# A change to a kernel

A Trainium2 kernel in raw Bass for eight cores. Each change is traced through the code before it is run; then its result is given, and at the end why.

## The inputs

From the reference program:

~~~python
kernel_name = 'mk_recurrent_d1_jaxref_1024_ae3cca'
def setup_inputs(seed: int = 0):
    np.random.seed(seed)
    _w = jnp.asarray
    def _L0_attn_setup():
        import jax, jax.numpy as jnp
        import numpy as np
        B_SZ, L, H, P = (4, 4096, 1024, 1024)
        R_MIN, R_MAX, MAX_PHASE = (0.0, 1.0, 6.28)
        key = jax.random.key(seed)
        ks = jax.random.split(key, 8)
        inputs = jax.random.normal(ks[0], (B_SZ, L, H), dtype=jnp.float32)
        u1 = jax.random.uniform(ks[1], (P,))
        nu = -0.5 * jnp.log(u1 * (R_MAX ** 2 - R_MIN ** 2) + R_MIN ** 2)
        nu_log = jnp.log(nu)
        u2 = jax.random.uniform(ks[2], (P,))
        theta_log = jnp.log(MAX_PHASE * u2)
        B_re = jax.random.normal(ks[3], (P, H)) * jnp.sqrt(0.5 / P)
        B_im = jax.random.normal(ks[4], (P, H)) * jnp.sqrt(0.5 / P)
        C_re = jax.random.normal(ks[5], (H, P)) * jnp.sqrt(1.0 / H)
        C_im = jax.random.normal(ks[6], (H, P)) * jnp.sqrt(1.0 / H)
        D = jax.random.normal(ks[7], (H,))
        diag_lambda = jnp.exp(-jnp.exp(nu_log) + 1j * jnp.exp(theta_log))
        gamma_log = jnp.log(jnp.sqrt(1.0 - jnp.abs(diag_lambda) ** 2))
        return {'inputs': inputs, 'nu_log': nu_log.astype(jnp.float32), 'theta_log': theta_log.astype(jnp.float32), 'B_re': B_re.astype(jnp.float32), 'B_im': B_im.astype(jnp.float32), 'C_re': C_re.astype(jnp.float32), 'C_im': C_im.astype(jnp.float32), 'D': D.astype(jnp.float32), 'gamma_log': gamma_log.astype(jnp.float32)}
    _L0_attn_in = _L0_attn_setup()
    def _L0_ffn_setup():
        import jax, jax.numpy as jnp
        import numpy as np
        HIDDEN = 1024
        INTER = 4096
        key = jax.random.key(seed)
        k1, k2, k3, k4, k5 = jax.random.split(key, 5)
        hidden_states = jax.random.normal(k1, (4, 2048, HIDDEN), dtype=jnp.float32)
        W1 = jax.random.normal(k2, (HIDDEN, INTER), dtype=jnp.float32) * (1.0 / np.sqrt(HIDDEN))
        b1 = jax.random.normal(k3, (INTER,), dtype=jnp.float32) * 0.02
        W2 = jax.random.normal(k4, (INTER, HIDDEN), dtype=jnp.float32) * (1.0 / np.sqrt(INTER))
        b2 = jax.random.normal(k5, (HIDDEN,), dtype=jnp.float32) * 0.02
        return {'hidden_states': hidden_states, 'W1': W1, 'b1': b1, 'W2': W2, 'b2': b2}
    _L0_ffn_in = _L0_ffn_setup()
    _d = {
        "L0_attn_inputs": _L0_attn_in["inputs"],
        "L0_attn_nu_log": _L0_attn_in["nu_log"],
        "L0_attn_theta_log": _L0_attn_in["theta_log"],
        "L0_attn_B_re": _L0_attn_in["B_re"],
        "L0_attn_B_im": _L0_attn_in["B_im"],
        "L0_attn_C_re": _L0_attn_in["C_re"],
        "L0_attn_C_im": _L0_attn_in["C_im"],
        "L0_attn_D": _L0_attn_in["D"],
        "L0_attn_gamma_log": _L0_attn_in["gamma_log"],
        "L0_ffn_W1": _L0_ffn_in["W1"],
        "L0_ffn_b1": _L0_ffn_in["b1"],
        "L0_ffn_W2": _L0_ffn_in["W2"],
        "L0_ffn_b2": _L0_ffn_in["b2"],
    }
    _x0 = _d["L0_attn_inputs"]
    _d["L0_attn_inputs"] = jax.random.normal(jax.random.fold_in(jax.random.key(seed), 1), (8, 8192, 1024), dtype=_x0.dtype)
    del _x0
    return _d
~~~

## The kernel

This version passes the check below. Parts that the changes do not touch are left out, as marked.

~~~python
import numpy as np
from contextlib import ExitStack
import concourse.bass as bass
import concourse.mybir as mybir
from concourse.bass_utils import run_bass_kernel_spmd
F32 = mybir.dt.float32
BF16 = mybir.dt.bfloat16
AF = mybir.ActivationFunctionType
ALU = mybir.AluOpType
H = 1024
I = 4096
T = 8192
N = 512
# ... lines 14 to 16 left out
TB = N // 128
EPS = 1e-5
# ... lines 19 to 21 left out
K0 = 2
ORDER = []
for _i in range(4):
    ORDER += [("B", _i), ("W1", 2 * _i), ("W1", 2 * _i + 1)]
FIRST = (ORDER + [("W2", _i) for _i in range(4)] + [("C", 0), ("C", 1)]
         + [("W2", _i) for _i in range(4, 8)] + [("C", 2), ("C", 3)])
NCH = len(FIRST)
PLACE = {c: i for i, c in enumerate(FIRST)}
# ... lines 30 to 36 stand in the diff
N_ALL = len(STEPS)
INDEX = {c: n for n, c in enumerate(STEPS)}
SLOTS = 6
GATE_SLOT = 6
SLOT, BEFORE = [], []
_free, _last = [0, 1, 2, GATE_SLOT], {}
for _n in range(N_ALL):
    if _n == N_COPY:
# ... lines 45 to 51 stand in the diff
    BEFORE.append(_last.get(_s))
    _last[_s] = _n
CASTS, LOADS, KEEPS, ORIGS = [], [], [], []
for _n in range(N_ALL):
    _b = BEFORE[_n]
    _c, _l, _k, _o = (CASTS[_b], LOADS[_b], KEEPS[_b], ORIGS[_b]) if _b is not None else (0, 0, 0, 0)
    CASTS.append(_c + (_n < NCH))
# ... lines 59 to 65 stand in the diff
OUTS = [(0, 0, 0), (0, 0, 1), (1, 1, 0), (1, 1, 1), (1, 0, 0), (1, 0, 1), (0, 1, 0), (0, 1, 1)]
P0, P1, P2, P3 = (4, 5), (6, 7), (0, 1), (2, 3)
OUT_BANK = [P0[0], P0[1], P2[0], P2[1], P3[0], P3[1], P1[0], P1[1]]
def build_program():
    nc = bass.Bass("TRN2", target_bir_lowering=False)
    x_d = nc.dram_tensor("x", [T, H], F32, kind="ExternalInput")
# ... lines 72 to 75 left out
    out_d = nc.dram_tensor("out", [T, H], F32, kind="ExternalOutput")
# ... lines 77 to 81 left out
    def sem(name):
        return es.enter_context(nc.semaphore(name))
# ... lines 84 to 92 left out
    xt = [sb(f"xt{i}", [128, TB * H], F32) for i in range(2)]
# ... lines 94 to 104 left out
    lnp = sb("lnp", [128, 16], F32)
    lnf = sb("lnf", [128, 16], F32)
    gmv = sb("gmv", [128, 8], F32)
    ident = sb("ident", [128, 128], BF16)
    vv = [vx[:, 2 * i * N:2 * (i + 1) * N] for i in range(4)]
    xn = vx
# ... lines 111 to 114 left out
    slots = ring + [gg.bitcast(BF16)]
    xT_of = [xT, ring[3]]
    xsr_of = [xsr, ring[4]]
    xsi_of = [xsi, ring[5]]
    xn_first = [vx, ring[4]]
    PS = es.enter_context(nc.psum_tensor("PS", [128, 4096], F32))
    def bk(b, n=1):
        return PS[:, b * 512:(b + n) * 512]
    d_par = sem("d_par")
    d_rows = sem("d_rows")
    d_x0 = [sem(f"d_x0_{i}") for i in range(TB)]
    d_x = [sem(f"d_x{i}") for i in range(2)]
    d_cast = [sem(f"d_cast{i}") for i in range(SLOTS + 1)]
    d_w = [sem(f"d_w{i}") for i in range(SLOTS)]
    d_keep = [sem(f"d_keep{i}") for i in range(SLOTS + 1)]
    d_sum = [sem(f"d_sum{i}") for i in range(SLOTS)]
# ... lines 131 to 136 stand in the diff
    t_p2 = sem("t_p2")
    t_w2 = sem("t_w2")
# ... lines 139 to 145 left out
    a_vv = sem("a_vv")
    a_h1 = sem("a_h1")
    a_sqrt = sem("a_sqrt")
    a_norm = sem("a_norm")
# ... lines 150 to 156 left out
    v_eps = sem("v_eps")
    v_ln = sem("v_ln")
# ... lines 159 to 162 left out
    v_out = sem("v_out")
    v_m5 = sem("v_m5")
    v_s = sem("v_s")
    v_piece = sem("v_piece")
# ... lines 167 to 170 left out
    c512 = ab[:, 16:24]
    sdp = ab[:, 32:48]
# ... lines 173 to 179 stand in the diff
    def xt_half(k, h):
        return bass.AP(xt[k % 2], h * 512, [[TB * H, 128], [H, TB], [1, 512]])
    def consumed(n):
# ... lines 183 to 189 stand in the diff
                return (t_p2, 4 * (i // 4) + i % 4 + 1) if i % 4 < 3 else (t_w2, 2 * i + 2)
            return (t_p2, 2 * i + 4) if i % 2 == 0 else (t_c, 4 * i + 4)
        kk = k - K0
        if kind == "B":
            return t_bu, 8 * k + 2 * i + 2
# ... lines 195 to 204 left out
    def landed(n):
        if n < NCH:
            return d_cast[SLOT[n]], 16 * CASTS[n]
        return d_w[SLOT[n]], 16 * LOADS[n]
    def kept(n):
        if n >= N_COPY:
# ... lines 211 to 217 stand in the diff
        if kind == "W2":
# ... lines 219 to 222 left out
    def blocks_in(n, loc, count):
        at, step = block_place(*STEPS[n][1:])
        return bass.AP(wt_d.ap().tensor, at + loc * step, [[4096, 128], [step, count], [1, 1024]])
# ... lines 226 to 233 left out
    def piece_rows(t, j):
        g, s, tb = j // 8, (j % 8) // 4, j % 4
        return bass.AP(t.ap().tensor, (s * N + tb * 128) * H + g * 256,
                       [[H, 128], [512, 2], [1, 256]])
    def piece_tile(j):
        if j in (4, 5):
            return yy[:, (j - 4) * 512:(j - 3) * 512]
        if j < 8:
            return vxf[:, (j % 6) * 512:(j % 6 + 1) * 512]
        return xt[1][:, (j - 8) * 512:(j - 7) * 512]
    def halves(ap):
        return ap.rearrange("p (a b) -> p a b", a=2)
    def ended(k, bank):
        if k < K0:
            return 8 + bank + 1
# ... lines 249 to 255 stand in the diff
                if BEFORE[n] < NCH:
                    eng.wait_ge(*kept(BEFORE[n]))
        def keep(n):
            eng.wait_ge(*landed(n))
# ... lines 260 to 272 stand in the diff
            if kind in ("V2", "VC"):
                src, made_of = fast_source(kind, i)
                for c in made_of:
                    eng.wait_ge(*kept(INDEX[(0,) + c]))
            else:
                src = copy_of((kind, i))
                eng.wait_ge(*kept(INDEX[(0, kind, i)]))
            eng.dma_start(ring[SLOT[n]][:, :], src).then_inc(d_w[SLOT[n]], 16)
        for tb in range(TB):
            eng.dma_start(xt[0][:, tb * H:(tb + 1) * H],
                          bass.AP(x_d.ap().tensor, tb * 128 * H, [[H, 128], [1, H]])
                          ).then_inc(d_x0[tb], 16)
# ... lines 285 to 311 stand in the diff
                eng.dma_start(out_rows(k - 1, 0), xt_half(k - 1, 0)).then_inc(d_out[0], 16)
            if c == 7 and k > K0:
                eng.wait_ge(v_out, 8 * k)
                eng.dma_start(out_rows(k - 1, 1), xt_half(k - 1, 1)).then_inc(d_out[1], 16)
# ... lines 316 to 322 stand in the diff
                eng.dma_start(xt[(k + 1) % 2][:, :], x_rows(k + 1)
                              ).then_inc(d_x[(k + 1) % 2], 16)
        k = NSTEP - 1
        for j, (b, h, q) in enumerate(OUTS):
            tb = 2 * b + q
            eng.wait_ge(v_out, 8 * k + j + 1)
            eng.dma_start(bass.AP(out_d.ap().tensor, (k * N + tb * 128) * H + h * 512,
                                  [[H, 128], [1, 512]]),
                          xt[k % 2][:, tb * H + h * 512:tb * H + (h + 1) * 512]
                          ).then_inc(d_out[h], 16)
        eng.wait_ge(d_rows, 32)
# ... lines 334 to 340 stand in the diff
                eng.wait_ge(t_w1, 64)
            if BEFORE[n] is not None:
                eng.wait_ge(*consumed(BEFORE[n]))
                eng.wait_ge(*kept(BEFORE[n]))
            eng.dma_start(slots[SLOT[n]][:, :],
# ... lines 346 to 381 stand in the diff
            eng.wait_ge(*landed(n))
            return slots[SLOT[n]]
        def transposes(k, c):
            b = xT_bank(k, c)
            src = xn_first[k] if k < K0 else xn
            if k >= K0:
                if c >= 2:
                    eng.wait_ge(a_xT, 8 * k + c - 1)
                else:
                    eng.wait_ge(v_c, ended(k - 1, b))
# ... lines 392 to 398 stand in the diff
                                  ident[:, :], start=True, stop=True)
            inst.then_inc(t_xT, 1)
        def bu_first():
            w = chunk(0, "B", 0)
            for c in range(4):
                transposes(0, c)
            for kc in range(CH):
                eng.wait_ge(a_xT, kc + 1)
                for comp in range(2):
                    inst = eng.matmul(bk(comp), w[:, comp * 1024 + kc * 128:
# ... lines 409 to 413 left out
            inst.then_inc(t_bu, 1)
        def bu_of(w, mi, p, right):
            for comp in range(2):
                for kc in range(CH):
                    o = mi * 2048 + comp * 1024 + kc * 128
                    inst = eng.matmul(bk(2 * (p % 2) + comp), w[:, o:o + 128],
                                      right[:, kc * N:(kc + 1) * N],
                                      start=(kc == 0), stop=(kc == CH - 1))
            inst.then_inc(t_bu, 1)
        def h1_of(w, ml, p, right):
            for kc in range(CH):
                o = ml * 1024 + kc * 128
                inst = eng.matmul(bk(4 + p % 4), w[:, o:o + 128],
                                  right[:, kc * N:(kc + 1) * N],
# ... lines 428 to 441 stand in the diff
                eng.wait_ge(a_h1, p - 3)
# ... lines 443 to 456 stand in the diff
            bu_pair(0, 1)
# ... lines 458 to 464 stand in the diff
                    for s in range(2):
                        for ml in range(4):
                            w1_pair(s, ch, ml)
            eng.wait_ge(a_vv, 16)
            eng.wait_ge(a_h1, 64)
# ... lines 470 to 472 left out
        def w2_pair(g):
            for q in range(4):
                w = chunk(0, "W2", 4 * g + q)
                for s in range(2):
                    for tb in range(TB):
                        b = 4 * s + tb
                        if q == 0 and g == 1:
# ... lines 480 to 486 stand in the diff
                if q < 3:
                    inst.then_inc(t_p2, 1)
        def cx_pair(g):
            if g == 0:
                eng.wait_ge(v_xs, 16)
            for q in range(2):
                w = chunk(0, "C", 2 * g + q)
                for s in range(2):
                    for tb in range(TB):
                        b = 4 * s + tb
                        if q == 0:
                            eng.wait_ge(v_f, 8 * g + b + 1)
# ... lines 499 to 505 stand in the diff
                            inst.then_inc(t_c, 1)
                        if (g, q, s) == (1, 1, 1):
                            if tb == 0:
                                eng.wait_ge(a_norm, TB * (K0 + 1))
                            transposes(K0, 2 * tb)
                            transposes(K0, 2 * tb + 1)
                if q == 0:
                    inst.then_inc(t_p2, 1)
        def bu(k, i):
            w = chunk(k, "B", i)
            for mi in range(2):
                m = 2 * i + mi
                if m >= 2:
                    eng.wait_ge(a_vv, 8 * k + m - 1)
# ... lines 520 to 522 left out
        def w1(k, i):
            w = chunk(k, "W1", i)
            for ml in range(4):
                mi = 4 * i + ml
                if mi >= 4:
                    eng.wait_ge(a_h1, 32 * k + mi - 3)
                else:
                    eng.wait_ge(v_c, ended(k - 1, 4 + mi))
# ... lines 531 to 537 left out
        def w2_fast(k):
            kk = k - K0
            def block(p, q, half, w, left, bank, start):
                for jl in range(8):
                    inst = eng.matmul(bk(bank), left(8 * half + jl, q),
# ... lines 543 to 545 left out
                if half == 0 and q == 1:
                    inst.then_inc(t_vc, 1)
                return inst
            for half in range(2):
                w = chunk(k, "V2", 2 * M1 + half)
                for q in range(2):
                    eng.wait_ge(a_h1, 32 * k + 29 + q)
                    inst = block(M1, q, half, w, lambda j, q: a11(h1, 0, j, q), P0[q], True)
                    if half == 1:
                        inst.then_inc(t_m1, 1)
            for half in range(2):
                w = chunk(k, "V2", 2 * M2 + half)
                for q in range(2):
                    eng.wait_ge(a_h1, 32 * (k + 1))
                    eng.wait_ge(a_cp, 12 * kk + q + 1)
                    inst = block(M2, q, half, w, lambda j, q: a11(h1, 16, j, q), P0[q], False)
                    if half == 1:
                        inst.then_inc(t_w2, 1)
            for half in range(2):
                w = chunk(k, "V2", 2 * M5 + half)
                for q in range(2):
                    eng.wait_ge(v_s, 16 * kk + q + 1)
                    eng.wait_ge(a_vv, 8 * (k + 1))
                    inst = block(M5, q, half, w, lambda j, q: xT[:, q * 2048 + j * 128:
                                                                 q * 2048 + j * 128 + 128],
                                 P3[q], True)
                    if half == 1:
                        inst.then_inc(t_m5, 1)
            for half in range(2):
                w = chunk(k, "V2", 2 * M6 + half)
                for q in range(2):
                    eng.wait_ge(v_s, 16 * kk + 4 + q + 1)
                    inst = block(M6, q, half, w, lambda j, q: a11(h1, 0, j, q), P1[q], False)
                    if half == 1:
                        inst.then_inc(t_m6, 1)
            for half in range(2):
                w = chunk(k, "V2", 2 * M7 + half)
                for q in range(2):
                    eng.wait_ge(a_cp, 12 * kk + 2 + q + 1)
                    inst = block(M7, q, half, w, lambda j, q: a21(h1, 0, j, q), P2[q], False)
                    if half == 1:
                        inst.then_inc(t_w2, 1)
            for half in range(2):
                w = chunk(k, "V2", 2 * M4 + half)
                for q in range(2):
                    eng.wait_ge(a_cp, 12 * kk + 4 + q + 1)
                    inst = block(M4, q, half, w, lambda j, q: a21(h1, 16, j, q), P3[q], False)
                    if half == 1:
                        inst.then_inc(t_w2, 1)
            for half in range(2):
                w = chunk(k, "V2", 2 * M3 + half)
                for q in range(2):
                    eng.wait_ge(v_s, 16 * kk + 6 + q + 1)
                    inst = block(M3, q, half, w, lambda j, q: a11(h1, 16, j, q), P1[q], False)
                    if half == 1:
                        inst.then_inc(t_w2, 1)
        def c_fast(k):
            kk = k - K0
            def block(q, w, left, bank, start):
                for j in range(CH):
                    inst = eng.matmul(bk(bank), left(j, q), columns(w, j),
# ... lines 607 to 609 left out
            def next_tokens(c):
                if k + 1 < NSTEP:
                    if c == 0:
                        eng.wait_ge(a_norm, TB * (k + 2))
# ... lines 614 to 652 left out
        eng.wait_ge(a_norm, TB)
# ... lines 654 to 677 left out
    def gg_fast(j):
# ... lines 679 to 681 left out
        return bass.AP(h1f, (8 * (1 - b) + 4 * q) * 256, [[8192, 128], [256, 4], [1, 128]])
    def m5_view(q):
        return bass.AP(h1f, (24 + 4 * q) * 256 + 128, [[8192, 128], [256, 4], [1, 128]])
    def quarters(ap):
# ... lines 686 to 697 stand in the diff
                    eng.wait_ge(d_op[j], 16)
            for tb in range(TB):
                o = 8 * (k % 2) + tb
# ... lines 701 to 718 stand in the diff
            if k == K0 and c == 0:
                eng.wait_ge(v_out, 8)
            if k > K0 and c == 0:
                eng.wait_ge(v_f, 8 * k)
            dst = xT_of[k] if k < K0 else xT
            eng.activation(dst[:, c * N:(c + 1) * N], bk(xT_bank(k, c)), AF.Identity
                           ).then_inc(a_xT, 1)
        def evict_vv(k, m):
            eng.wait_ge(t_bu, 8 * k + m + 1)
            if 8 * k + m >= 4:
                eng.wait_ge(v_u, 8 * k + m - 3)
            eng.activation(vv[m % 4], bk(2 * (m % 2), 2), AF.Identity,
                           scale=gam_t[:, m:m + 1]).then_inc(a_vv, 1)
        def evict_h1(k, mi):
            eng.wait_ge(t_w1, 32 * k + mi + 1)
            if k == K0 and mi == 16:
                eng.wait_ge(v_out, 16)
            if k > K0 and mi in (0, 4, 8, 12):
                eng.wait_ge(v_out, 8 * (k - 1) + {0: 3, 4: 4, 8: 7, 12: 8}[mi])
            eng.activation(h1[:, mi * N:(mi + 1) * N], bk(4 + mi % 4), AF.Relu,
                           bias=b1[:, mi:mi + 1]).then_inc(a_h1, 1)
        def evict_pair_vv(p):
            m = FIRST_BU[p][1]
            eng.wait_ge(t_bu, p + 1)
            if p >= 4:
                eng.wait_ge(v_u, p - 3)
            eng.activation(vv[p % 4], bk(2 * (p % 2), 2), AF.Identity,
                           scale=gam_t[:, m:m + 1]).then_inc(a_vv, 1)
        def evict_pair_h1(p):
            s, mi = FIRST_H1[p]
            eng.wait_ge(t_w1, p + 1)
            if s == 1:
                eng.wait_ge(a_norm, 2 * TB)
# ... lines 752 to 757 stand in the diff
            elif j < 6:
                eng.wait_ge(v_xs, 16)
            elif j < 8:
                eng.wait_ge(d_op[j - 6], 16)
            else:
                eng.wait_ge(t_w2, 16)
            eng.dma_start(halves(piece_tile(j)), piece_rows(x_d, j)).then_inc(d_xp[j % 8], 16)
# ... lines 765 to 768 left out
        def skip_pair(j):
            p = 8 * ((j % 8) // 4) + j % 4
            if j == 0:
                eng.wait_ge(v_xs, 16)
            if j >= 4:
                eng.wait_ge(v_out, j - 3)
            eng.wait_ge(d_xp[j % 8], 16 * (j // 8 + 1))
            eng.activation(pq[:, (j % 4) * 512:(j % 4 + 1) * 512], piece_tile(j), AF.Identity,
                           scale=lnf[:, p:p + 1], bias=lnf[:, p + 4:p + 5]).then_inc(a_d, 1)
        def first_pass():
            for c in range(CH):
# ... lines 780 to 817 stand in the diff
                gate_pair(j)
            for j in range(8, 16):
                load_piece(j)
            for j in range(8, 13):
                skip_pair(j)
# ... lines 823 to 829 left out
        def copy(src, dst):
            eng.activation(bk(dst), bk(src), AF.Identity).then_inc(a_cp, 1)
# ... lines 832 to 835 left out
        def skip_norm(k, j):
# ... lines 837 to 842 left out
            else:
                eng.wait_ge(v_out, 8 * k + j - 4 + 1)
# ... lines 845 to 847 left out
        def w2_fast(k):
            kk = k - K0
            eng.wait_ge(a_h1, 32 * (k + 1))
# ... lines 851 to 857 left out
            eng.wait_ge(a_vv, 8 * (k + 1))
# ... lines 859 to 873 left out
        def c_fast(k):
# ... lines 875 to 883 left out
            for q in range(2):
                eng.wait_ge(t_m5, 4 * kk + 2 + q + 1)
                eng.activation(m5_view(q), quarters(bk(P3[q])), AF.Identity).then_inc(a_m5, 1)
# ... lines 887 to 904 left out
        eng.wait_ge(a_tab, 1)
# ... lines 906 to 919 stand in the diff
        first_pass()
        for k in range(K0, NSTEP):
            for i in range(4):
                evict_vv(k, 2 * i)
                evict_vv(k, 2 * i + 1)
                for ml in range(8):
# ... lines 926 to 928 left out
    def vector_program(eng):
        count = {}
        def mark(inst, sem_=v_seq):
            count[sem_.name] = count.get(sem_.name, 0) + 1
            inst.then_inc(sem_, 1)
            return sem_, count[sem_.name]
        def view(t, off, dims):
            return bass.AP(t, off, dims)
        def mv(tb):
            return gmv[:, 2 * tb:2 * tb + 2]
        def ln_stats(k):
            eng.wait_ge(*x_landed(k))
            for tb in range(TB):
                for j in range(2):
                    done = mark(eng.bn_stats(st[:, tb * 12 + 6 * j:tb * 12 + 6 * j + 6],
                                             xt[k % 2][:, tb * H + 512 * j:tb * H + 512 * j + 512]))
            o = 8 * (k % 2)
            eng.wait_ge(*done)
# ... lines 947 to 978 stand in the diff
            rnd = tiny8[:, :]
            eng.wait_ge(a_tab, 4)
            t = mark(eng.tensor_scalar(rnd, th, 1.0 / TWO_PI, None, ALU.mult))
            eng.wait_ge(*t)
            t = mark(eng.tensor_scalar(rnd, rnd, RND_M, -RND_M, ALU.add, ALU.add))
# ... lines 984 to 1037 left out
        def state(m, p, xr, xi):
# ... lines 1039 to 1046 left out
            eng.wait_ge(a_vv, p + 1)
# ... lines 1048 to 1061 left out
            e_s = view(yy, 2 * N - 1, [[2 * N, 128], [-N, 2]])
            t = mark(eng.tensor_tensor(tiny[:, :], e_s, sdp[:, 2 * m:2 * m + 2], ALU.mult))
            q = mark(eng.tensor_tensor(p1, y3, cc, ALU.mult))
            eng.wait_ge(*t)
            mark(eng.scalar_tensor_tensor(carry[:, 2 * m:2 * m + 2], e, c512[:, m:m + 1], tiny[:, :],
# ... lines 1067 to 1073 stand in the diff
            mark(eng.tensor_tensor(xr[:, m * N:(m + 1) * N], P1[:, 0:N], P2[:, 0:N], ALU.subtract))
            t = mark(eng.scalar_tensor_tensor(xi[:, m * N:(m + 1) * N], P1[:, N:], -1.0, P2[:, N:],
                                              ALU.mult, ALU.subtract), v_xs)
# ... lines 1077 to 1079 left out
        def skip_pair(j):
            d = pq[:, (j % 4) * 512:(j % 4 + 1) * 512]
            if j == 0:
                eng.wait_ge(d_rows, 32)
            eng.wait_ge(a_d, j + 1)
            t = mark(eng.tensor_tensor(halves(d), halves(d), row_half(d_rep, j), ALU.mult))
            eng.wait_ge(*t)
        def gate_pair(j):
            if j == 0:
                eng.wait_ge(*kept(max(n for n in range(NCH) if SLOT[n] == GATE_SLOT)))
# ... lines 1090 to 1092 left out
        def combine_pair(j):
# ... lines 1094 to 1096 left out
            t = mark(eng.tensor_tensor(d, d, bk(j % 8), ALU.add), v_c)
            eng.wait_ge(*t)
            eng.wait_ge(a_g, j + 1)
            t = mark(eng.tensor_tensor(d, d, gate_tile(j), ALU.mult))
            eng.wait_ge(*t)
# ... lines 1102 to 1108 stand in the diff
            eng.wait_ge(*t)
            t = mark(eng.tensor_tensor(b12, b22, b12, ALU.subtract))
            eng.wait_ge(*t)
            t = mark(eng.tensor_tensor(b22, b22, b11, ALU.subtract))
            eng.wait_ge(*t)
            mark(eng.tensor_tensor(b21, b21, b22, ALU.subtract), v_piece)
        def tiles(t, row, off, n):
            return view(t, off, [[row, 128], [N, n], [1, 128]])
        def h_sums_early(k):
            eng.wait_ge(a_h1, 32 * (k + 1))
# ... lines 1119 to 1190 left out
        def combine_fast(k, j):
# ... lines 1192 to 1205 left out
            t = mark(eng.tensor_tensor(quarters(d), quarters(d), gate_view(j), ALU.mult))
            eng.wait_ge(*t)
            t = mark(eng.tensor_tensor(x, x, d, ALU.add), v_out)
            eng.wait_ge(*t)
        def gate_view(j):
# ... lines 1211 to 1228 stand in the diff
            sums(16)
            for j in range(4):
                combine_pair(j)
                skip_pair(j + 4)
# ... lines 1233 to 1252 left out
        def step_end_fast(k):
# ... lines 1254 to 1287 left out
            combine_fast(k, 6)
# ... lines 1289 to 1303 stand in the diff
            for m in range(CH):
# ... lines 1305 to 1314 left out
def lay_out(B_re, B_im, C_re, C_im, W1, W2):
# ... lines 1316 to 1324 stand in the diff
           L0_attn_B_im, L0_attn_C_re, L0_attn_C_im, L0_attn_D,
           L0_attn_gamma_log, L0_ffn_W1, L0_ffn_b1, L0_ffn_W2, L0_ffn_b2):
    def f32(a):
        return np.ascontiguousarray(np.asarray(a, dtype=np.float32))
    x = f32(L0_attn_inputs)
    columns = [f32(a).reshape(-1, 128).T for a in
# ... lines 1331 to 1345 left out
~~~

## The check

Each version is built for the chip and then run in the instruction-level simulator with its race detector on. The run must end, and the outputs must be finite and agree with the reference within bounds. A version can fail by a data race, a semaphore race, a deadlock, NaN or inf, wrong values, a read of memory that it has not written, or a refusal by the build. The simulator fills memory that was never written with NaN and refuses most reads of bytes that still belong to an earlier tile. The race detector takes semaphore waits and drains, with what follows from them, as order. Queue order serves between TensorE's matmuls and transposes, except in the row-tile case below; on another engine it does not order a compute instruction's write after an earlier compute instruction's read, whatever the distance. It also counts as data races, when nothing orders them, two engines on one PSUM bank and 32-partition quadrant, reads included; two matmuls from different row tiles of one tiling mode into one bank and quadrant; and two Pool instructions in which different Q7 cores both read or both write the same 16 partitions, the cores being counted from each operand's start partition. A wait on an engine's compute instruction covers its earlier compute instructions. Most reads of SBUF or PSUM bytes last written under another tensor's name are refused, padding included.

## Change 1, to the kernel above

~~~diff
--- before.py
+++ after.py
@@ -30,7 +30,7 @@
 N_COPY = len(ORDER)
 PRODUCTS = ["b11", "b21", "t1", "t2", "t3", "t4", "b22"]
 M1, M2, M5, M6, M7, M4, M3 = range(7)
-LOC = {"b11": 0, "b21": 1, "b22": 2, "t1": 3, "t4": 4, "t3": 5, "t2": 6}
+LOC = {"b11": 0, "b21": 1, "b22": 2, "t1": 3, "t4": 4, "t2": 5, "t3": 6}
 FAST_ORDER = ORDER + [("V2", _i) for _i in range(14)] + [("VC", _i) for _i in range(7)]
 STEPS = [(0, kind, i) for kind, i in FIRST] + [(k, kind, i) for k in range(K0, NSTEP)
                                                for kind, i in FAST_ORDER]
@@ -45,7 +45,7 @@
         _free.remove(GATE_SLOT)
         _free.append(3)
     if _n == NCH:
-        _free += [4, 5]
+        _free[3:3] = [4, 5]
     _s = _free.pop(0)
     _free.append(_s)
     SLOT.append(_s)
@@ -59,7 +59,8 @@
     LOADS.append(_l + (_n >= NCH))
     KEEPS.append(_k + (_n < N_COPY))
     ORIGS.append(_o + (N_COPY <= _n < NCH))
-FIRST_BU = [(s, 2 * i + mi) for i in range(4) for s in range(2) for mi in range(2)]
+FIRST_BU = ([(s, m) for s in range(2) for m in range(4)]
+            + [(s, 2 * i + mi) for i in range(2, 4) for s in range(2) for mi in range(2)])
 FIRST_W1 = ([(0, 0), (0, 1), (1, 0), (1, 1)]
             + [(s, ch) for ch in range(2, 8) for s in range(2)])
 FIRST_H1 = [(s, 4 * ch + ml) for s, ch in FIRST_W1 for ml in range(4)]
@@ -131,6 +132,8 @@
     d_orig = [sem(f"d_orig{i}") for i in range(SLOTS)]
     d_xp = [sem(f"d_xp{i}") for i in range(8)]
     d_op = [sem(f"d_op{i}") for i in range(8)]
+    d_x1 = [sem(f"d_x1_{i}") for i in range(TB)]
+    d_oq = [sem(f"d_oq{i}") for i in range(8)]
     d_out = [sem(f"d_out{i}") for i in range(2)]
     t_bu = sem("t_bu")
     t_w1 = sem("t_w1")
@@ -173,7 +176,7 @@
     def x_rows(k):
         return bass.AP(x_d.ap().tensor, k * N * H, [[H, 128], [128 * H, TB], [1, H]])
     def x_landed(k):
-        return d_x[k % 2], 16 * ((k + 1) // 2)
+        return d_x[k % 2], 16 * (k // 2)
     def out_rows(k, h):
         return bass.AP(out_d.ap().tensor, k * N * H + h * 512,
                        [[H, 128], [128 * H, TB], [1, 512]])
@@ -183,7 +186,7 @@
         k, kind, i = STEPS[n]
         if n < NCH:
             if kind == "B":
-                return t_bu, 4 * i + 4
+                return t_bu, 6 + 2 * i if i < 2 else 4 * i + 4
             if kind == "W1":
                 return t_w1, 12 + 4 * i if i < 2 else 8 * i + 8
             if kind == "W2":
@@ -211,7 +214,7 @@
             return d_sum[SLOT[n]], 16 * ORIGS[n]
         return d_keep[SLOT[n]], 16 * KEEPS[n]
     def orig_kept(n):
-        return d_orig[SLOT[n]], 32 * ORIGS[n]
+        return d_orig[SLOT[n]], 16 * ORIGS[n]
     def copy_of(c):
         return bass.AP(wb_d.ap().tensor, PLACE[c] * 128 * 4096, [[4096, 128], [1, 4096]])
     def block_place(kind, i):
@@ -249,7 +252,7 @@
         return 8 * k + OUT_BANK.index(bank) + 1
     def sync_program(eng):
         def slot_free(n):
-            if n == NCH + 4:
+            if n == NCH + 3:
                 eng.wait_ge(t_c, 16)
             if BEFORE[n] is not None:
                 eng.wait_ge(*consumed(BEFORE[n]))
@@ -260,13 +263,12 @@
             eng.dma_start(copy_of(STEPS[n][1:]), slots[SLOT[n]][:, :]).then_inc(d_keep[SLOT[n]], 16)
         def keep_blocks(n):
             eng.wait_ge(*landed(n))
-            eng.dma_start(blocks_in(n, 0, 2), slots[SLOT[n]][:, 0:2048].rearrange(
-                "p (a b) -> p a b", a=2)).then_inc(d_orig[SLOT[n]], 16)
-            eng.dma_start(blocks_in(n, 2, 1), slots[SLOT[n]][:, 3072:4096].rearrange(
-                "p (a b) -> p a b", a=1)).then_inc(d_orig[SLOT[n]], 16)
-        def store_piece(j):
-            eng.wait_ge(v_out, j + 1)
-            eng.dma_start(piece_rows(out_d, j), halves(piece_tile(j))).then_inc(d_op[j % 8], 16)
+            eng.dma_start(blocks_in(n, 0, 3), slots[SLOT[n]][:, 0:3072].rearrange(
+                "p (a b) -> p a b", a=3)).then_inc(d_orig[SLOT[n]], 16)
+        def keep_sums(n):
+            eng.wait_ge(v_piece, n - N_COPY + 1)
+            eng.dma_start(blocks_in(n, 3, 4), slots[SLOT[n]][:, :].rearrange(
+                "p (a b) -> p a b", a=4)).then_inc(d_sum[SLOT[n]], 16)
         def load(n):
             k, kind, i = STEPS[n]
             slot_free(n)
@@ -285,27 +287,42 @@
             if tb == 0:
                 eng.dma_start(par[:, :], par_d.ap()).then_inc(d_par, 16)
         eng.wait_ge(*landed(0))
-        eng.dma_start(xt[1][:, :], x_rows(1)).then_inc(d_x[1], 16)
-        eng.wait_ge(d_x[1], 16)
+        for tb in range(TB):
+            eng.dma_start(xt[1][:, tb * H:(tb + 1) * H],
+                          bass.AP(x_d.ap().tensor, (N + tb * 128) * H, [[H, 128], [1, H]])
+                          ).then_inc(d_x1[tb], 16)
+        eng.wait_ge(*landed(3))
         for n in range(N_COPY):
             keep(n)
-        for n in range(N_COPY, 19):
+        for n in range(N_COPY, N_COPY + 4):
             keep_blocks(n)
-        for j in range(8):
-            store_piece(j)
-        keep_blocks(19)
-        keep_blocks(20)
+        keep_sums(12)
+        keep_sums(13)
+        keep_blocks(16)
+        keep_sums(14)
+        keep_blocks(17)
+        for n in (15, 16, 17):
+            keep_sums(n)
+            keep_blocks(n + 3)
+        keep_sums(18)
         eng.wait_ge(t_p2, 6)
         eng.dma_start(xt[0][:, :], x_rows(2)).then_inc(d_x[0], 16)
         keep_blocks(21)
+        keep_sums(19)
         keep_blocks(22)
+        keep_sums(20)
         keep_blocks(23)
-        for n in range(NCH, N_ALL):
+        keep_sums(21)
+        load(24)
+        load(25)
+        keep_sums(22)
+        load(26)
+        load(27)
+        load(28)
+        keep_sums(23)
+        for n in range(NCH + 5, N_ALL):
             k, kind, i = STEPS[n]
             c = n - INDEX[(k, "B", 0)]
-            if n == NCH + 2:
-                for j in range(8, 16):
-                    store_piece(j)
             load(n)
             if c == 6 and k > K0:
                 eng.wait_ge(v_out, 8 * (k - 1) + 6)
@@ -316,7 +333,7 @@
             if c == 9 and k < NSTEP - 1:
                 if k == K0:
                     for j in range(8):
-                        eng.wait_ge(d_op[j], 32)
+                        eng.wait_ge(d_oq[j], 16)
                 else:
                     for h in range(2):
                         eng.wait_ge(d_out[h], 16 * (k - K0))
@@ -334,7 +351,8 @@
         for h in range(2):
             eng.wait_ge(d_out[h], 16 * (NSTEP - 1 - K0 + TB))
         for j in range(8):
-            eng.wait_ge(d_op[j], 32)
+            eng.wait_ge(d_op[j], 16)
+            eng.wait_ge(d_oq[j], 16)
     def gpsimd_program(eng):
         def cast(n):
             if n == N_COPY + 3:
@@ -346,36 +364,34 @@
                           bass.AP(w_d.ap().tensor, PLACE[STEPS[n][1:]] * 128 * 4096,
                                   [[4096, 128], [1, 4096]])
                           ).then_inc(d_cast[SLOT[n]], 16)
-        def keep_sums(n):
-            eng.wait_ge(v_piece, n - N_COPY + 1)
-            eng.dma_start(blocks_in(n, 3, 4), slots[SLOT[n]][:, :].rearrange(
-                "p (a b) -> p a b", a=4)).then_inc(d_sum[SLOT[n]], 16)
+        def store_piece(j):
+            eng.wait_ge(v_out, j + 1)
+            eng.dma_start(piece_rows(out_d, j), halves(piece_tile(j))).then_inc(d_oq[j % 8], 16)
         eng.memset(pq[:, 0:128], 1.0).then_inc(p_id, 1)
         eng.wait_ge(p_id, 1)
         eng.affine_select(pq[:, 128:256], pq[:, 0:128], [[1, 128]], ALU.is_equal, 0.0,
                           base=0, channel_multiplier=-1).then_inc(p_id, 1)
         eng.wait_ge(d_x0[1], 16)
-        for n in range(16):
-            if n == 2:
-                eng.wait_ge(d_x[1], 16)
+        for n in range(NCH):
+            if n == 3:
+                eng.wait_ge(d_x1[TB - 1], 16)
             cast(n)
             if n == 8:
                 for dst, src in ((d_rep, dv_d), (b2_rep, b2_d)):
                     eng.dma_start(dst[:, :], bass.AP(src.ap().tensor, 0, [[0, 128], [1, H]])
                                   ).then_inc(d_rows, 16)
-        for n in range(12, 20):
-            keep_sums(n)
-            cast(n + 4)
-        for n in range(20, 24):
-            keep_sums(n)
+        for j in range(8, 16):
+            store_piece(j)
     def xT_bank(k, c):
         if k > K0:
             return P0[c % 2]
         if k == K0:
             return P2[c % 2]
-        return c % 4 + (4 if k == 0 else 0)
+        return c % 4 + 4
     def columns(w, j):
         return bass.AP(w, j * 256, [[4096, 128], [2048, 2], [1, 256]])
+    def first_columns(w, j):
+        return bass.AP(w, j * 256, [[4096, 128], [3072 if j < 4 else 1024, 2], [1, 256]])
     def tensor_program(eng):
         def chunk(k, kind, i):
             n = INDEX[(k, kind, i)]
@@ -392,7 +408,7 @@
             elif c >= 4:
                 eng.wait_ge(a_xT, 8 * k + c - 3)
             elif k == 1:
-                eng.wait_ge(a_vv, 2)
+                eng.wait_ge(a_h1, 5 + c)
             for tb in range(TB):
                 inst = eng.matmul(bk(b)[:, tb * 128:(tb + 1) * 128],
                                   src[:, tb * H + c * 128:tb * H + (c + 1) * 128],
@@ -428,14 +444,14 @@
                                   start=(kc == 0), stop=(kc == CH - 1))
             inst.then_inc(t_w1, 1)
         def bu_pair(i, s):
-            w = chunk(0, "B", i)
             for mi in range(2):
-                p = 4 * i + 2 * s + mi
-                if p == 0:
-                    continue
-                if p >= 2:
-                    eng.wait_ge(a_vv, p - 1)
-                bu_of(w, mi, p, xT_of[s])
+                bu_one(s, 2 * i + mi)
+        def bu_one(s, m):
+            p = FIRST_BU.index((s, m))
+            w = chunk(0, "B", m // 2)
+            if p >= 2:
+                eng.wait_ge(a_vv, p - 1)
+            bu_of(w, m % 2, p, xT_of[s])
         def w1_pair(s, i, ml):
             p = FIRST_H1.index((s, 4 * i + ml))
             if p >= 4:
@@ -443,14 +459,15 @@
             h1_of(chunk(0, "W1", i), ml, p, xT_of[s])
         def first_pass():
             bu_first()
-            bu_pair(0, 0)
+            bu_one(0, 1)
             for i in range(2):
                 for ml in range(4):
-                    if (i, ml) == (1, 3):
-                        eng.wait_ge(a_norm, 2 * TB)
-                        for c in range(4):
-                            transposes(1, c)
                     w1_pair(0, i, ml)
+            bu_one(0, 2)
+            eng.wait_ge(a_norm, 2 * TB)
+            for c in range(4):
+                transposes(1, c)
+            bu_one(0, 3)
             for c in range(4, CH):
                 transposes(1, c)
             eng.wait_ge(a_xT, 16)
@@ -458,7 +475,12 @@
             for i in range(2):
                 for ml in range(4):
                     w1_pair(1, i, ml)
-            for i in range(1, 4):
+            bu_pair(1, 1)
+            for ch in (2, 3):
+                for s in range(2):
+                    for ml in range(4):
+                        w1_pair(s, ch, ml)
+            for i in range(2, 4):
                 bu_pair(i, 0)
                 bu_pair(i, 1)
                 for ch in (2 * i, 2 * i + 1):
@@ -480,7 +502,7 @@
                             eng.wait_ge(v_c, b + 1)
                         for j in range(8):
                             inst = eng.matmul(bk(b), h1_tile(s, 4 * q + j % 4 + 16 * (j // 4), tb),
-                                              columns(w, j), start=(q == 0 and j == 0),
+                                              first_columns(w, j), start=(q == 0 and j == 0),
                                               stop=(q == 3 and j == 7), skip_group_check=True)
                         if q == 3:
                             inst.then_inc(t_w2, 1)
@@ -499,7 +521,7 @@
                         for j in range(8):
                             xs = (xsr_of if j < 4 else xsi_of)[s]
                             o = (4 * q + j % 4) * N + tb * 128
-                            inst = eng.matmul(bk(b), xs[:, o:o + 128], columns(w, j),
+                            inst = eng.matmul(bk(b), xs[:, o:o + 128], first_columns(w, j),
                                               start=(q == 0 and j == 0),
                                               stop=(q == 1 and j == 7), skip_group_check=True)
                         if q == 1:
@@ -686,12 +708,11 @@
         return ap.rearrange("p (a b) -> p a b", a=4)
     def scalar_program(eng):
         def ln_root(k):
-            eng.wait_ge(v_eps, k + TB)
-            t = lnf if k < K0 else lnp
-            eng.activation(t[:, 8 * (k % 2):8 * (k % 2) + 4], t[:, 8 * (k % 2):8 * (k % 2) + 4],
-                           AF.Sqrt).then_inc(a_sqrt, 1)
+            o = 8 * (k % 2)
+            eng.wait_ge(v_eps, k - K0 + 1 + 2 * TB)
+            eng.activation(lnp[:, o:o + 4], lnp[:, o:o + 4], AF.Sqrt).then_inc(a_sqrt, 1)
         def norm(k):
-            eng.wait_ge(v_ln, k + TB)
+            eng.wait_ge(v_ln, k - K0 + 1 + 2 * TB)
             eng.wait_ge(v_u, 8 * k)
             if k == K0:
                 for j in (2, 3, 6, 7):
@@ -701,18 +722,15 @@
                 eng.activation(xn[:, tb * H:(tb + 1) * H], xt[k % 2][:, tb * H:(tb + 1) * H],
                                AF.Identity, scale=lnp[:, o:o + 1], bias=lnp[:, o + 4:o + 5]
                                ).then_inc(a_norm, 1)
-        def second_norm(tb):
-            eng.wait_ge(v_ln, 1 + TB)
-            eng.activation(xn_first[1][:, tb * H:(tb + 1) * H], xt[1][:, tb * H:(tb + 1) * H],
-                           AF.Identity, scale=lnf[:, 8 + tb:9 + tb], bias=lnf[:, 12 + tb:13 + tb]
-                           ).then_inc(a_norm, 1)
-        def first_root(tb):
-            eng.wait_ge(v_eps, tb + 1)
-            eng.activation(lnf[:, tb:tb + 1], lnf[:, tb:tb + 1], AF.Sqrt).then_inc(a_sqrt, 1)
-        def first_norm(tb):
-            eng.wait_ge(v_ln, tb + 1)
-            eng.activation(xn[:, tb * H:(tb + 1) * H], xt[0][:, tb * H:(tb + 1) * H],
-                           AF.Identity, scale=lnf[:, tb:tb + 1], bias=lnf[:, tb + 4:tb + 5]
+        def first_root(s, tb):
+            o = 8 * s + tb
+            eng.wait_ge(v_eps, s * TB + tb + 1)
+            eng.activation(lnf[:, o:o + 1], lnf[:, o:o + 1], AF.Sqrt).then_inc(a_sqrt, 1)
+        def first_norm(s, tb):
+            o = 8 * s + tb
+            eng.wait_ge(v_ln, s * TB + tb + 1)
+            eng.activation(xn_first[s][:, tb * H:(tb + 1) * H], xt[s][:, tb * H:(tb + 1) * H],
+                           AF.Identity, scale=lnf[:, o:o + 1], bias=lnf[:, o + 4:o + 5]
                            ).then_inc(a_norm, 1)
         def evict_xT(k, c):
             eng.wait_ge(t_xT, 8 * k + c + 1)
@@ -752,6 +770,9 @@
             t, o = h1_columns(s, mi)
             eng.activation(t[:, o:o + N], bk(4 + p % 4), AF.Relu,
                            bias=b1[:, mi:mi + 1]).then_inc(a_h1, 1)
+        def store_piece(j):
+            eng.wait_ge(v_out, j + 1)
+            eng.dma_start(piece_rows(out_d, j), halves(piece_tile(j))).then_inc(d_op[j % 8], 16)
         def load_piece(j):
             if j < 4:
                 eng.wait_ge(v_u, 16)
@@ -780,38 +801,49 @@
                 evict_xT(0, c)
             evict_pair_vv(0)
             evict_pair_vv(1)
-            for p in range(6):
+            for p in range(4):
                 evict_pair_h1(p)
-            ln_root(1)
-            second_norm(0)
-            second_norm(1)
-            evict_pair_h1(6)
-            second_norm(2)
-            second_norm(3)
+            for tb in range(TB):
+                evict_pair_h1(4 + tb)
+                first_root(1, tb)
+                if tb:
+                    first_norm(1, tb - 1)
+            evict_pair_vv(2)
+            first_norm(1, TB - 1)
             for c in range(4):
                 evict_xT(1, c)
-            evict_pair_h1(7)
+            evict_pair_vv(3)
             for c in range(4, CH):
                 evict_xT(1, c)
-            for i in range(4):
+            evict_pair_vv(4)
+            evict_pair_vv(5)
+            for p in range(8, 16):
+                evict_pair_h1(p)
+            evict_pair_vv(6)
+            evict_pair_vv(7)
+            for p in range(16, 32):
+                evict_pair_h1(p)
+            for i in range(2, 4):
                 for p in range(4 * i, 4 * i + 4):
-                    if p >= 2:
-                        evict_pair_vv(p)
+                    evict_pair_vv(p)
                 for p in range(16 * i, 16 * i + 16):
-                    if p >= 8:
-                        evict_pair_h1(p)
+                    evict_pair_h1(p)
             for j in range(6):
                 load_piece(j)
             for j in range(4):
                 skip_pair(j)
             for j in range(8):
                 gate_pair(j)
-            skip_pair(4)
-            skip_pair(5)
-            load_piece(6)
-            load_piece(7)
-            skip_pair(6)
-            skip_pair(7)
+            for j in range(2):
+                store_piece(j)
+                skip_pair(4 + j)
+            for j in range(2):
+                load_piece(6 + j)
+            for j in range(2, 4):
+                store_piece(j)
+                skip_pair(4 + j)
+            for j in range(4, 8):
+                store_piece(j)
             ln_root(K0)
             norm(K0)
             for j in range(8, 16):
@@ -906,14 +938,14 @@
         eng.activation(r_tab, nu, AF.Exp, scale=-1.0).then_inc(a_tab, 1)
         eng.activation(gam_t, gam, AF.Exp).then_inc(a_tab, 1)
         eng.activation(th, th, AF.Exp).then_inc(a_tab, 1)
-        first_root(0)
-        first_root(1)
-        first_norm(0)
-        first_root(2)
-        first_norm(1)
-        first_root(3)
-        first_norm(2)
-        first_norm(3)
+        first_root(0, 0)
+        first_root(0, 1)
+        first_norm(0, 0)
+        first_root(0, 2)
+        first_norm(0, 1)
+        first_root(0, 3)
+        first_norm(0, 2)
+        first_norm(0, 3)
         eng.wait_ge(v_tab, 3)
         eng.activation(lad[:, 8:16], ab[:, 48:56], AF.Sin).then_inc(a_tab, 1)
         eng.activation(lad[:, 0:8], ab[:, 56:64], AF.Sin).then_inc(a_tab, 1)
@@ -947,32 +979,31 @@
             for tb in range(TB):
                 agg = mark(eng.bn_aggr(mv(tb), st[:, tb * 12:tb * 12 + 12]))
             eng.wait_ge(*agg)
-            mark(eng.tensor_scalar((lnf if k < K0 else lnp)[:, o:o + 4],
-                                   view(gmv, 1, [[8, 128], [2, 4]]), EPS, None, ALU.add), v_eps)
+            mark(eng.tensor_scalar(lnp[:, o:o + 4], view(gmv, 1, [[8, 128], [2, 4]]), EPS, None, ALU.add), v_eps)
         def ln_finish(k):
             o = 8 * (k % 2)
-            p = lnf if k < K0 else lnp
-            eng.wait_ge(a_sqrt, k + TB)
-            t = mark(eng.reciprocal(p[:, o:o + 4], p[:, o:o + 4]))
-            eng.wait_ge(*t)
-            mark(eng.scalar_tensor_tensor(p[:, o + 4:o + 8], view(gmv, 0, [[8, 128], [2, 4]]),
-                                          -1.0, p[:, o:o + 4], ALU.mult, ALU.mult), v_ln)
-        def first_stats(tb):
-            eng.wait_ge(d_x0[tb], 16)
+            eng.wait_ge(a_sqrt, k - K0 + 1 + 2 * TB)
+            t = mark(eng.reciprocal(lnp[:, o:o + 4], lnp[:, o:o + 4]))
+            eng.wait_ge(*t)
+            mark(eng.scalar_tensor_tensor(lnp[:, o + 4:o + 8], view(gmv, 0, [[8, 128], [2, 4]]),
+                                          -1.0, lnp[:, o:o + 4], ALU.mult, ALU.mult), v_ln)
+        def first_stats(s, tb):
+            eng.wait_ge((d_x0, d_x1)[s][tb], 16)
             for j in range(2):
                 t = mark(eng.bn_stats(st[:, tb * 12 + 6 * j:tb * 12 + 6 * j + 6],
-                                      xt[0][:, tb * H + 512 * j:tb * H + 512 * j + 512]))
+                                      xt[s][:, tb * H + 512 * j:tb * H + 512 * j + 512]))
             eng.wait_ge(*t)
             t = mark(eng.bn_aggr(mv(tb), st[:, tb * 12:tb * 12 + 12]))
             eng.wait_ge(*t)
-            mark(eng.tensor_scalar(lnf[:, tb:tb + 1], gmv[:, 2 * tb + 1:2 * tb + 2], EPS, None,
-                                   ALU.add), v_eps)
-        def first_finish(tb):
-            eng.wait_ge(a_sqrt, tb + 1)
-            t = mark(eng.reciprocal(lnf[:, tb:tb + 1], lnf[:, tb:tb + 1]))
-            eng.wait_ge(*t)
-            mark(eng.scalar_tensor_tensor(lnf[:, tb + 4:tb + 5], gmv[:, 2 * tb:2 * tb + 1],
-                                          -1.0, lnf[:, tb:tb + 1], ALU.mult, ALU.mult), v_ln)
+            mark(eng.tensor_scalar(lnf[:, 8 * s + tb:8 * s + tb + 1],
+                                   gmv[:, 2 * tb + 1:2 * tb + 2], EPS, None, ALU.add), v_eps)
+        def first_finish(s, tb):
+            o = 8 * s + tb
+            eng.wait_ge(a_sqrt, s * TB + tb + 1)
+            t = mark(eng.reciprocal(lnf[:, o:o + 1], lnf[:, o:o + 1]))
+            eng.wait_ge(*t)
+            mark(eng.scalar_tensor_tensor(lnf[:, o + 4:o + 5], gmv[:, 2 * tb:2 * tb + 1],
+                                          -1.0, lnf[:, o:o + 1], ALU.mult, ALU.mult), v_ln)
         def angles():
             wrap = ab[:, 48:56]
             cw = ab[:, 56:64]
@@ -1067,7 +1098,7 @@
                                           ALU.mult, ALU.add))
             q = mark(eng.tensor_tensor(p2, ys, ss, ALU.mult))
             eng.wait_ge(*q)
-            if p == 2:
+            if p == 4:
                 eng.wait_ge(t_xT, 16)
             if p >= 16 and m == 0:
                 eng.wait_ge(t_c, p)
@@ -1102,7 +1133,7 @@
             t = mark(eng.tensor_tensor(x, x, d, ALU.add), v_out)
             eng.wait_ge(*t)
         def sums(n):
-            b11, b21, b12, b22 = [slots[SLOT[n]][:, j * 1024:(j + 1) * 1024] for j in range(4)]
+            b11, b21, b22, b12 = [slots[SLOT[n]][:, j * 1024:(j + 1) * 1024] for j in range(4)]
             eng.wait_ge(*consumed(n))
             eng.wait_ge(*orig_kept(n))
             t = mark(eng.tensor_tensor(b11, b12, b11, ALU.subtract))
@@ -1211,18 +1242,21 @@
             g = gg_fast(j)
             return g if OUTS[j][1] == 1 else quarters(g)
         def first_pass():
-            ln_stats(1)
             tables_high(0)
-            ln_finish(1)
+            first_stats(1, 0)
+            for tb in range(1, TB):
+                first_stats(1, tb)
+                first_finish(1, tb - 1)
+            first_finish(1, TB - 1)
             for p, (s, m) in enumerate(FIRST_BU):
                 state(m, p, xsr_of[s], xsi_of[s])
                 if p == 1:
                     tables_high(4)
             sums(12)
             sums(13)
-            sums(14)
             for j in range(4):
                 skip_pair(j)
+            sums(14)
             for j in range(8):
                 gate_pair(j)
             sums(15)
@@ -1289,15 +1323,15 @@
             combine_fast(k, 7)
         eng.wait_ge(p_id, 2)
         mark(eng.tensor_copy(ident[:, :], pq[:, 128:256]), v_tab)
-        first_stats(0)
-        first_stats(1)
-        first_finish(0)
-        first_stats(2)
-        first_finish(1)
-        first_stats(3)
-        first_finish(2)
+        first_stats(0, 0)
+        first_stats(0, 1)
+        first_finish(0, 0)
+        first_stats(0, 2)
+        first_finish(0, 1)
+        first_stats(0, 3)
+        first_finish(0, 2)
         angles()
-        first_finish(3)
+        first_finish(0, 3)
         tables()
         first_pass()
         for k in range(K0, NSTEP):
@@ -1316,9 +1350,11 @@
     b = np.stack([B_re, B_im]).reshape(2, 4, 2, 128, 8, 128).transpose(1, 5, 2, 0, 4, 3)
     b = b.reshape(4, 128, 4096)
     w1 = W1.reshape(8, 128, 8, 4, 128).transpose(2, 1, 3, 0, 4).reshape(8, 128, 4096)
-    w2 = W2.reshape(2, 4, 4, 128, 2, 2, 256).transpose(5, 1, 3, 4, 0, 2, 6).reshape(8, 128, 4096)
+    w2 = W2.reshape(2, 4, 4, 128, 2, 2, 256).transpose(5, 1, 3, 4, 0, 2, 6)
+    w2 = np.ascontiguousarray(w2).reshape(8, 128, 4, 1024)[:, :, [0, 1, 3, 2]].reshape(8, 128, 4096)
     c = np.stack([C_re, C_im]).reshape(2, 2, 2, 256, 2, 4, 128)
-    c = c.transpose(2, 4, 6, 1, 0, 5, 3).reshape(4, 128, 4096)
+    c = np.ascontiguousarray(c.transpose(2, 4, 6, 1, 0, 5, 3)).reshape(4, 128, 4, 1024)
+    c = c[:, :, [0, 1, 3, 2]].reshape(4, 128, 4096)
     of = {"B": b, "W1": w1, "W2": w2, "C": c}
     return np.ascontiguousarray(np.stack([of[kind][i] for kind, i in FIRST]))
 def kernel(L0_attn_inputs, L0_attn_nu_log, L0_attn_theta_log, L0_attn_B_re,
~~~

### Trace

1. Hunks in order.
- `LOC`: t2 and t3 swap.
- Slot list at `NCH`: 4, 5 inserted before 3.
- `FIRST_BU`: new order of the first eight pairs.
- New sems `d_x1` and `d_oq`; `x_landed` now 16*(k//2).
- `consumed` for B; `orig_kept` 16 per chunk; `slot_free` wait moved to NCH+3.
- Sync: `keep_blocks` as one DMA, `keep_sums` arrives, `store_piece` leaves, and the issue order is new.
- Pool: casts all 24 chunks, stores pieces 8..15.
- `xT_bank`: k=1 moves to banks 4..7. `first_columns` is added.
- Tensor: transposes wait, `bu_one`, order, `first_columns`.
- Scalar: per-tile norm of row block 1, stores of pieces 0..7, new eviction order.
- Vector: per-tile stats for s=1, the p==4 wait, b22/b12 swapped, `sums(14)` later.
- Host: block permutation [0,1,3,2] for W2 and C.

2. Block layout. The old host order is block = 2*col + row: b11, b21, b12, b22. After [0,1,3,2] it is b11, b21, b22, b12. `first_columns` for j=0 gives 0 and 3072 (b11, b12). For j=4 it gives 1024 and 1024+1024=2048 (b21, b22). The largest end, at j=3, is 768+3072+256=4096, in bounds. C has the same block axes. `keep_blocks` stores columns 0:3072 at locs 0,1,2, which are b11, b21, b22 as in `LOC`. The sums are in place: the old `LOC` had position 2 (b12) at loc 5 as t3 and position 3 (b22) at loc 6 as t2. Now position 2 is b22, so t2 is 5 and t3 is 6. The values agree.

3. Slots. 0..11 cycle through 0,1,2,G; 12..23 cycle through 0,1,2,3. At n=24 the list is [0,1,2,4,5,3], so 24→0, 25→1, 26→2, 27→4, 28→5, 29→3. Does slot 4 or 5 get overwritten while it holds xsr/xsi for s=1? The load of 27 waits `t_c` 16, the end of the C pairs, and 28 follows it in the same issuing program. Slot 3 at 29 has BEFORE=23, with waits on `consumed(23)` = t_c 16 and its `d_sum`. Guarded.

4. The new `FIRST_BU`: p0..3 are s=0, m=0..3; p4..7 are s=1, m=0..3. B0 is last read at p=5, and `6 + 2*i` gives 6. B1 is last read at p=7, giving 8. B2 ends at p=11, giving 12. Tensor order is p0, p1, W1 pairs 0..7, p2, transposes(1, 0..3), p3, transposes 4..7, p4, p5, pairs 8..15, p6, p7. This matches the list. Scalar evicts vv 0,1, h1 0..3, h1 4..7, vv 2, xT 0..3, vv 3, xT 4..7, vv 4,5, h1 8..15, vv 6,7, h1 16..31: the same order as production.

5. PSUM for transposes(1,c) is now bank 4+c%4. h1 pair 4+c was the last user of bank 4+c. The wait `a_h1, 5 + c` needs exactly that eviction. For c=4..7 the wait is a_xT 9..12, the evictions of c-4. Pair 8 on bank 4 comes after `a_xT, 16`. p2 uses banks 0,1 after a_vv 1, and p3 banks 2,3 after a_vv 2. No bank is shared unordered.

6. Does scalar or tensor stall in that stretch? Tensor reaches p2 (chunk 3, a_vv 1) before it waits a_norm 8, so vv 2 can be evicted; then first_norm(1,3) runs, then transposes. vv 4 needs v_u 1, from state(0), which vector reaches after its s=1 stats. Those stats need a_sqrt 5..8 from first_root(1,tb), and each follows h1 4+tb, produced before p2. Cast 4 waits t_bu 6, but nothing up to p5 needs a chunk beyond 3. Cast 3 waits d_x1[3], issued by sync after chunk 0 lands. There is no cycle.

7. The stats moved to tiles. v_eps, a_sqrt and v_ln each reach 4+4=8; for K0 the wait is 2-2+1+8=9, the first step statistic. a_norm is 8, then 12 = TB*(K0+1). `gmv` and `st` are reused by s=1: the aggregate of (1,tb) follows a wait on its own bn_stats, which covers the earlier vector reads in first_finish(0,tb). lnf columns 8..15 match skip_pair's p = 8*s+tb. The p==4 wait on t_xT 16 protects ring[4], which is xn_first[1] and the first xsr target of s=1; p=2,3 now write s=0 buffers. That fits.

8. Rows of x: block 1 now uses d_x1, so x_rows(2) is the first on d_x[0] and x_rows(3) the first on d_x[1]. k=2 waits 16, k=3 waits 16, k=4 waits 32. Right.

9. Pieces. Scalar stores 0 and 1 before load_piece(6), (7), which wait d_op[0], [1] at 16; pieces 6, 7 reuse the vxf tiles of 0, 1. norm(K0) waits d_op 2,3,6,7 before writing vx. skip_pair(4) needs v_out 1, and vector's combine_pair(0) comes before its skip_pair(4). Pieces 8..15 leave xt[1] on d_oq; the x_rows(3) load waits every d_oq at 16, and the end waits both sets. Pieces 4, 5 lie in yy; the guard before state rewrites yy is not traced here.

10. Sync's merged keeps, tested for a cycle. keep_blocks(16) needs cast 16, which needs d_sum of 12: keep_sums(12) was issued before. keep_blocks(17) needs 13; 18 needs 14; 19 needs 15; 20 needs 16; 21 needs 17; 22 needs 18; 23 needs 19. Each keep_sums precedes. load(24) needs sums 20, load(25) needs 21, load(26) needs 22, and load(29) needs 23, issued after load(28). `v_piece` counts follow vector order 12,13,14,...; sums(14) follows skip_pair(3), fed by pieces that wait only v_u/v_xs.

11. The x_rows(2) load now comes after keep_sums(18) and t_p2 6, where before keep_sums(16) sufficed. Does vector take ln_stats(K0) before sums(18)? Those vector lines are left out. sums(18) is ready at t_p2 5, earlier than the load's own t_p2 6, so the printed timing is consistent; no printed line closes a cycle.

12. Semaphore sharing. d_orig is incremented once per keep by 16, and a slot's next keep follows the cast that waited on the previous d_sum, itself after orig_kept. d_sum is ordered likewise. The Trainium skill's page on DMA says a DMA's data has landed only at the full 16; every wait is at such a multiple, with one transfer in flight per semaphore.

13. Weighing: every count and layout traced closes. The riskiest new access is the k=1 transposes writing banks 4..7 among the h1 pairs, closed by `eng.wait_ge(a_h1, 5 + c)`. What remains open is the unseen vector order around ln_stats(K0), a possible deadlock. The forecast is that the version passes.

Verdict before the run: it passes the check (chance of passing: 82 in 100).

### Result

The version passed the check. It also gave the right result on a Trainium2 chip.

## Why change 1 passed

A near version failed with a semaphore race:

~~~text
SemaphoreRace: SP (I-137) increments semaphore 104:d_x0_2 from 16 to 32 and is not ordered after DVE (I-5630)'s wait for it >= 16, which can be met by SP (I-132) (incremented it to 16) and also by this update: on hardware the wait may pass after either.
~~~

From that version to this one:

~~~diff
--- before.py
+++ after.py
@@ -133,4 +133,5 @@
     d_xp = [sem(f"d_xp{i}") for i in range(8)]
     d_op = [sem(f"d_op{i}") for i in range(8)]
+    d_x1 = [sem(f"d_x1_{i}") for i in range(TB)]
     d_oq = [sem(f"d_oq{i}") for i in range(8)]
     d_out = [sem(f"d_out{i}") for i in range(2)]
@@ -290,5 +291,5 @@
             eng.dma_start(xt[1][:, tb * H:(tb + 1) * H],
                           bass.AP(x_d.ap().tensor, (N + tb * 128) * H, [[H, 128], [1, H]])
-                          ).then_inc(d_x0[tb], 16)
+                          ).then_inc(d_x1[tb], 16)
         eng.wait_ge(*landed(3))
         for n in range(N_COPY):
@@ -374,5 +375,5 @@
         for n in range(NCH):
             if n == 3:
-                eng.wait_ge(d_x0[TB - 1], 32)
+                eng.wait_ge(d_x1[TB - 1], 16)
             cast(n)
             if n == 8:
@@ -839,7 +840,7 @@
             for j in range(2):
                 load_piece(6 + j)
-                store_piece(2 + j)
-            for j in range(2):
-                skip_pair(6 + j)
+            for j in range(2, 4):
+                store_piece(j)
+                skip_pair(4 + j)
             for j in range(4, 8):
                 store_piece(j)
@@ -988,5 +989,5 @@
                                           -1.0, lnp[:, o:o + 4], ALU.mult, ALU.mult), v_ln)
         def first_stats(s, tb):
-            eng.wait_ge(d_x0[tb], 16 * (s + 1))
+            eng.wait_ge((d_x0, d_x1)[s][tb], 16)
             for j in range(2):
                 t = mark(eng.bn_stats(st[:, tb * 12 + 6 * j:tb * 12 + 6 * j + 6],
~~~

The easiest place to break is the tile-wise load of row block 1. Sync issues it after `eng.wait_ge(*landed(0))`, which says only that weight chunk 0 has landed. Of the `d_x0` semaphores, Pool's cast of that chunk waits for `d_x0[1]` alone, so nothing there orders the loads after the Vector engine's waits on `d_x0`.

The near version counted both blocks on `d_x0[tb]` and waited for `16 * (s + 1)`. Its message names the pair: SP I-137 raises d_x0_2 from 16 to 32 and is not ordered after DVE I-5630's wait for 16, which I-132 was meant to meet. Nothing printed orders tile 2's first load before its second is issued, so both may be in flight. The Trainium skill's page on DMA says that a wait can then pass on the other transfer's engine counts; this near version on the chip is not run.

The passing version increments `d_x1[tb]` and waits `eng.wait_ge((d_x0, d_x1)[s][tb], 16)`, so each of these semaphores has one increment of 16 and one meaning. The rule that decides the case, that two unordered increments must not each alone be able to meet one wait, comes from the message; the DMA page agrees.

The repair also moves the Scalar engine's `store_piece` calls, which has nothing to do with that message. In the near version `store_piece(3)` waited for `v_out` 4 before `skip_pair(6)` ran. The Vector engine raises `v_out` to 4 in `combine_pair(3)`, after its own `skip_pair(6)`, which waits for `a_d` 7 from the Scalar engine's `skip_pair(6)`. By the printed lines that is a deadlock, a second fault that the message does not report; the passing version issues `skip_pair(6)` before `store_piece(3)`.

The trace in hindsight. Step 13 names the `k=1` transposes as riskiest and closes them soundly: `5 + c` is the eviction of pair 4+c. Steps 6 and 8 mention `d_x1` but never ask what sharing `d_x0` would do, so the nearest risk was met only by step 12's general sentence. That sentence is false: "one transfer in flight per semaphore". `d_rows` takes two DMAs issued back to back and is waited at 32, a total that needs both. Step 11 is also wrong that "before keep_sums(16) sufficed": the old Sync program ran `store_piece(0)` to `store_piece(7)` before the `x_rows(2)` load, so that load also came after `v_out` 8. Step 9 checks `skip_pair(4)` but not the order of `store_piece(3)` and `skip_pair(6)`. Step 9 leaves the guard of yy untraced and step 11 rests on left-out lines; the pass settles both doubts for the simulator, the deadlock around `ln_stats(K0)` included, and the chip run gave the right result.

To carry over. When a whole-block load is split into tiles that could reuse an earlier block's semaphores, check that each new increment is ordered after the earlier block's wait or after the increments which that wait counted, or that the tile has a semaphore of its own.
